# A change to a kernel

A Trainium2 kernel in raw Bass. Each change is traced through the code before it is run; then its result is given, and at the end why.

## The inputs

From the reference program:

~~~python
kernel_name = 'mk_xattn_ffn_d1_seqx_r8_7290b5'
~~~

The reference program's inputs, by name, type and shape:

~~~text
x: float32 [64, 64, 128]
ctx_1024: float32 [64, 64, 128]
L0_xattn_ln_g: float32 [128]
L0_xattn_ln_b: float32 [128]
L0_xattn_cln_g: float32 [128]
L0_xattn_cln_b: float32 [128]
L0_xattn_Wq: float32 [128, 1024]
L0_xattn_Wkv: float32 [128, 128]
L0_xattn_Wo: float32 [1024, 128]
L0_xattn_Wff1: float32 [128, 1024]
L0_xattn_Wff2: float32 [512, 128]
L0_ffn_ln1_g: float32 [128]
L0_ffn_ln1_b: float32 [128]
L0_ffn_ln2_g: float32 [128]
L0_ffn_ln2_b: float32 [128]
L0_ffn_wq: float32 [128, 128]
L0_ffn_bq: float32 [128]
L0_ffn_wk: float32 [128, 128]
L0_ffn_bk: float32 [128]
L0_ffn_wv: float32 [128, 128]
L0_ffn_bv: float32 [128]
L0_ffn_wo: float32 [128, 128]
L0_ffn_bo: float32 [128]
L0_ffn_gate_w: float32 [128, 8]
L0_ffn_gate_b: float32 [8]
L0_ffn_w1: float32 [8, 128, 512]
L0_ffn_b1: float32 [8, 512]
L0_ffn_w2: float32 [8, 512, 128]
L0_ffn_b2: float32 [8, 128]
~~~

## The kernel

This version passes the check below. Parts that the changes do not touch are left out, as marked.

~~~python
from contextlib import ExitStack
import concourse.bass as bass
from concourse import mybir
from concourse.alu_op_type import AluOpType as ALU
F32 = mybir.dt.float32
I32 = mybir.dt.int32
ACT = mybir.ActivationFunctionType
AX_X = mybir.AxisListType.X
P = 128
SEQ = 64
PER_TILE = P // SEQ
TILES = 4
GT = TILES * P
GB = GT // SEQ
HEADS = 16
HP = HEADS // 2
D1 = 64
D2 = P // HEADS
FF = 512
FC = FF // P
EXPERTS = 8
BLOCK = 128
BA = BLOCK // P
WIDE = 128
EPS = 1e-5
SCALE1 = float(D1) ** -0.5
SCALE2 = float(D2) ** -0.5
LN_G, LN_B, CLN_G, CLN_B, LN1_G, LN1_B, LN2_G, LN2_B, BQ, BK = range(10)
EW1, EW2, EB1, EB2, EN = 0, FF, FF + FC * P, FF + FC * P + FC, FF + FC * P + FC + P
RN, RT, RI, ROW = 0, P, 2 * P, 2 * P + 1
SLOTS = 6
def psum_uses(attn1, attn2, prepare, route):
    uses = []
# ... lines 34 to 39 left out
    if attn1:
        uses += [f"Q{h}" for h in range(1, HP)]
    for p in range(TILES):
        if attn1 and p:
            uses += [f"o1a{p - 1}", f"o1b{p - 1}"]
        if attn2 and p == 0:
            uses += ["H", "k2", "q2", "v2a", "v2b"]
        if attn1:
            uses += [f"fh{p}", f"fg{p}"]
        if attn2 and p:
            uses += [f"o2{p - 1}"]
    if attn1:
# ... lines 52 to 64 left out
    placed, bank = [], 0
    for name in uses:
        placed.append((name, bank))
        if not (attn1 and name in (f"o2{TILES - 1}", "O", "P")):
            bank = 1 - bank
    return placed
MIDDLE_VECTOR_STEPS = 41
class Step:
    def __init__(self, g, attn1, attn2, prepare, route, before):
        self.g, self.attn1, self.attn2, self.prepare, self.route = g, attn1, attn2, prepare, route
        self.uses = psum_uses(attn1, attn2, prepare, route)
        self.used = [before(0), before(1)]
    def bank(self, name):
        return dict(self.uses)[name]
    def full(self, name):
        bank = self.bank(name)
        return self.used[bank] + [n for n, b in self.uses if b == bank].index(name) + 1
    def item1(self, p):
        return TILES * self.g + p
    def item2(self, p):
        return TILES * (self.g - 1) + p
def wait(engine, semaphore, value):
    if isinstance(value, int) and value <= 0:
        return
    engine.wait_ge(semaphore, value)
def build(nc, x, ctx_in, wq1, wk1, wv1, wo1, wff1, wff2, wq2, wk2, wv2, wo2, vectors, bv, bo, gate_w,
# ... lines 91 to 97 left out
    sorted_in = nc.dram_tensor("sorted_in", [idle_at + BLOCK, ROW], F32, kind="Internal").ap()
    es = ExitStack()
    with es:
        def sb(name, shape, dt=F32):
            return es.enter_context(nc.sbuf_tensor(name, shape, dt))
        def ps(name, shape):
            return es.enter_context(nc.psum_tensor(name, shape, F32))
        def sem(name):
            return es.enter_context(nc.semaphore(name))
# ... lines 107 to 147 left out
        prob2 = sb("prob2", [P, HEADS, SEQ])
        pT1 = sb("pT1", [P, HP, P])
        pT2 = sb("pT2", [P, HP, P])
# ... lines 151 to 154 left out
        hnT = sb("hnT", [P, GT])
        q2T = sb("q2T", [P, GT])
        k2T = sb("k2T", [P, GT])
        v2block = sb("v2block", [P, GB, HP + WIDE // (PER_TILE * 2 * D2) - 1, 2, D2])
        kspread = sb("kspread", [P, 2, PER_TILE, HEADS, SEQ])
        o2 = sb("o2", [P, TILES, P])
        o2T = q2T
        h2T = hnT
        max1 = sb("max1", [P, HEADS])
        max2 = sb("max2", [P, HEADS])
        sum1 = sb("sum1", [P, HEADS])
        sum2 = sb("sum2", [P, HEADS])
        inv1 = sb("inv1", [P, HEADS])
        inv2 = sb("inv2", [P, HEADS])
        rows_out = sb("rows_out", [P, TILES, ROW])
        logits = sb("logits", [P, TILES, EXPERTS])
        chosen_wide = sb("chosen_wide", [P, WIDE])
# ... lines 172 to 196 left out
        def from_buffer(buffer, at, shape):
            names = "abcd"[:len(buffer.shape) - 1]
            flat = buffer[:].rearrange(f"p {' '.join(names)} -> p ({' '.join(names)})")
            if len(shape) == 1:
                return flat[:, at:at + shape[0]]
            return flat[:, at:at + shape[0] * shape[1]].rearrange("p (a b) -> p a b", a=shape[0])
# ... lines 203 to 210 left out
        shared = [ps(f"shared{i}", [P, GT]) for i in range(2)]
# ... lines 212 to 225 left out
        dve_done = sem("dve_done")
        bank_full = [sem(f"bank_full{i}") for i in range(2)]
        bank_free = [sem(f"bank_free{i}") for i in range(2)]
# ... lines 229 to 233 left out
        score2_full = sem("score2_full")
        score2_free = sem("score2_free")
        exp2_done = sem("exp2_done")
        inv2_ready = sem("inv2_ready")
        prob2_ready = sem("prob2_ready")
        tr_full = sem("tr_full")
        tr_free = sem("tr_free")
        tanh_done = sem("tanh_done")
# ... lines 242 to 245 left out
        positions_ready = sem("positions_ready")
# ... lines 247 to 260 left out
        FIRST = dict(attn1=True, attn2=False, prepare=True, route=False)
        SECOND = dict(attn1=True, attn2=True, prepare=True, route=False)
        MID = dict(attn1=True, attn2=True, prepare=True, route=True)
        LAST = dict(attn1=True, attn2=True, prepare=False, route=True)
        DRAIN = dict(attn1=False, attn2=True, prepare=False, route=True)
        ROUTE = dict(attn1=False, attn2=False, prepare=False, route=True)
        def in_bank(kind, b):
            return sum(bank == b for _, bank in psum_uses(**kind))
        def first_step():
            return Step(0, before=lambda b: 1, **FIRST)
        def second_step():
            return Step(1, before=lambda b: 1 + in_bank(FIRST, b), **SECOND)
        def at_middle(g, b):
            return 1 + in_bank(FIRST, b) + in_bank(SECOND, b) + (g - 2) * in_bank(MID, b)
        def middle_step(g):
            return Step(g, before=lambda b: at_middle(g, b), **MID)
        def last_step():
            return Step(groups - 1, before=lambda b: at_middle(groups - 1, b), **LAST)
        def drain_step():
            return Step(groups, before=lambda b: at_middle(groups - 1, b) + in_bank(LAST, b), **DRAIN)
        def route_step():
            return Step(groups + 1, before=lambda b: at_middle(groups - 1, b) + in_bank(LAST, b)
                        + in_bank(DRAIN, b), **ROUTE)
        def wait_read(engine, s, name):
            engine.wait_ge(bank_free[s.bank(name)], s.full(name))
        def group_rows(rows, g):
            return rows[:, bass.ds(g * TILES, TILES), :] if not isinstance(g, int) else \
                rows[:, g * TILES:(g + 1) * TILES, :]
        def run_pipeline(engine, body):
            body(first_step())
            body(second_step())
            with engine.Fori(2, groups - 1) as g:
                body(middle_step(g))
            body(last_step())
            body(drain_step())
            body(route_step())
        def transposes_before(s):
            if isinstance(s.g, int) and s.g == 0:
                return 0
            return TILES + (s.g - 1) * 2 * TILES
# ... lines 301 to 311 left out
        def tr_index(s, which, p):
            return transposes_before(s) + tr_order[(s.attn1, s.attn2)].index((which, p))
        def mid_bank(slot, c):
            at = c // 2 * GT + c % 2 * BLOCK
            return (score1, score2)[slot][:].rearrange("p h j -> p (h j)")[:, at:at + BLOCK]
        def turned_bank(slot):
            return transposed[:].rearrange("p h c -> p (h c)")[:, slot % 2 * GT:slot % 2 * GT + BLOCK]
        def y_bank(slot):
            return shared[slot % 2][:, 0:BLOCK]
        block = es.enter_context(nc.Block())
        WEIGHTS_IN = 16 * 16
        def for_blocks(engine, run):
            for s in range(SLOTS):
                run(s, s, 1)
            with engine.Fori(1, blocks // SLOTS) as i:
                for slot in range(SLOTS):
                    run(SLOTS * i + slot, slot, i + 1)
            for s in range(blocks // SLOTS * SLOTS, blocks):
                run(s, s % SLOTS, s // SLOTS + 1)
        def put_filling(engine, some):
            engine.wait_ge(filling_at_ready, 1)
            for e in some:
                at = engine.value_load(filling_at[0:1, e:e + 1], min_val=0, max_val=idle_at - BLOCK)
                engine.dma_start(sorted_in[bass.ds(at, BLOCK), :].rearrange("(p a) d -> p a d", p=P),
                                 filling[:]).then_inc(filled, 16)
# ... lines 337 to 364 left out
            def load_block(s, slot, nth):
                wait(sp, y_ready, s - SLOTS + 1)
                at = sp.value_load(block_at_i[0:1, bass.ds(s, 1)], min_val=0, max_val=idle_at)
                sp.dma_start(block_rows[slot], sorted_in[bass.ds(at, BLOCK), :].rearrange(
                    "(p a) d -> p a d", p=P)).then_inc(block_in[slot], 16)
# ... lines 370 to 377 left out
        def _(pool):
            steps = [0]
            def step(ins):
                steps[0] += 1
                ins.then_inc(const_step, 1)
                pool.wait_ge(const_step, steps[0])
            nc.gpsimd.memset(ident[:], 0.0)
            nc.gpsimd.memset(head_mask[:], 1.0)
# ... lines 386 to 391 left out
            nc.gpsimd.memset(chosen_wide[:], 0.0)
            nc.gpsimd.memset(gw_s[:], 0.0)
            step(nc.gpsimd.memset(below[:], 1.0))
            step(nc.gpsimd.affine_select(out=ident[:], in_=ident[:], compare_op=ALU.not_equal, fill=1.0,
                                         base=0, pattern=[[-1, P]], channel_multiplier=1))
            step(nc.gpsimd.affine_select(out=head_mask[:], in_=head_mask[:], compare_op=ALU.is_ge, fill=0.0,
                                         base=0, pattern=[[-D2, HEADS]], channel_multiplier=1))
# ... lines 399 to 413 left out
            def spread(s, p):
                for b in range(PER_TILE):
                    at = (PER_TILE * p + b) * SEQ
                    ins = nc.gpsimd.tensor_tensor(
                        kspread[:, p % 2, b], k2T[:, None, at:at + SEQ].to_broadcast([P, HEADS, SEQ]),
                        head_mask[:, :, None].to_broadcast([P, HEADS, SEQ]), ALU.mult)
                ins.then_inc(spread_ready, 1)
            def normalise(prob, inv, inv_ready, count, ready):
                pool.wait_ge(inv_ready, count + 1)
                nc.gpsimd.tensor_tensor(prob[:], prob[:], inv[:, :, None].to_broadcast([P, HEADS, SEQ]),
                                        ALU.mult).then_inc(ready, 1)
            def inverse_root(which, n, ready, count, done):
                pool.wait_ge(ready, count)
                nc.gpsimd.tensor_tensor(rstd[which][:, 0:n], var[which][:, 0:n], minus_half[:, 0:n],
                                        ALU.pow).then_inc(done, 1)
            for turn, n in ((1, 2 * TILES), (2, TILES)):
                inverse_root("next", n, next_var_ready, turn, next_rstd_ready)
            def scatter(s):
                for t in range(TILES):
                    nc.gpsimd.indirect_dma_start(
                        out=sorted_in, out_offset=bass.IndirectOffsetOnAxis(ap=position_i[:, t:t + 1], axis=0),
                        in_=rows_out[:, t, :], in_offset=None).then_inc(scattered, 16)
            def body(s):
                if not (s.attn1 or s.attn2):
                    pool.wait_ge(positions_ready, groups)
                    scatter(s)
                    return
                if s.attn2:
                    for turn in (1, 2):
                        inverse_root("rows", TILES, var_ready, 3 * (s.g - 1) + turn, rstd_ready)
                    wait_read(pool, s, "k2")
                    spread(s, 0)
                for p in range(TILES):
                    if s.attn2 and p:
                        normalise(prob2, inv2, inv2_ready, s.item2(p - 1), prob2_ready)
                    if s.prepare and p in (1, 3):
                        inverse_root("next", 2 * TILES if p == 1 else TILES, next_var_ready,
                                     2 * (s.g + 1) + (p + 1) // 2, next_rstd_ready)
                    if s.attn1:
                        normalise(prob1, inv1, inv1_ready, s.item1(p), prob1_ready)
                    if s.attn2 and p + 1 < TILES:
                        if p:
                            pool.wait_ge(score2_full, s.item2(p - 1) + 1)
                        spread(s, p + 1)
                if s.attn2:
                    if s.route:
                        pool.wait_ge(positions_ready, s.g - 1)
                    normalise(prob2, inv2, inv2_ready, s.item2(TILES - 1), prob2_ready)
                    if s.route:
                        scatter(s)
                    inverse_root("rows", TILES, var_ready, 3 * s.g, rstd_ready)
            run_pipeline(pool, body)
            def block_out(s, slot, nth):
                pool.wait_ge(block_in[slot], 16 * nth)
                pool.wait_ge(expert_w_ready, s + 1)
                wait(pool, y_ready, s)
                rest = block_rows[slot][:, :, RT:RT + P]
                nc.gpsimd.tensor_tensor(rest, rest, expert_w[slot][:, None, EB2:EB2 + P].to_broadcast([P, BA, P]),
                                        ALU.add).then_inc(rest_ready, 1)
                if not (isinstance(s, int) and s == 0):
                    store(s - 1, (slot - 1) % SLOTS)
            def store(s, slot):
                for a in range(BA):
                    nc.gpsimd.indirect_dma_start(
                        out=out, out_offset=bass.IndirectOffsetOnAxis(ap=token_i[:, slot, a:a + 1], axis=0),
                        in_=y_rows[slot][:, a, :], in_offset=None, bounds_check=tokens - 1,
                        oob_is_err=False).then_inc(out_stored[slot], 16)
            for_blocks(pool, block_out)
            pool.wait_ge(y_ready, blocks)
            store(blocks - 1, (blocks - 1) % SLOTS)
        @block.scalar
        def _(act):
            def take(s, name):
                act.wait_ge(bank_full[s.bank(name)], s.full(name))
                return shared[s.bank(name)]
            def affine(to, bank, gain, bias):
                return nc.scalar.activation(to[:], bank[:], ACT.Identity, bias=vec[:, bias:bias + 1],
                                            scale=vec[:, gain:gain + 1])
            def free(s, name, ins):
                ins.then_inc(bank_free[s.bank(name)], 1)
            def copy_out(which, to, s, p):
                act.wait_ge(tr_full, tr_index(s, which, p) + 1)
                nc.scalar.copy(to[:, 0:HP // 2, :], transposed[:, 0:HP // 2, :])
                nc.scalar.copy(to[:, HP // 2:, :], transposed[:, HP // 2:, :]).then_inc(tr_free, 1)
            def out1(s, p):
                for b in range(PER_TILE):
                    bank = take(s, f"o1{'ab'[b]}{p}")
                    at = p * P + b * SEQ
                    free(s, f"o1{'ab'[b]}{p}",
                         nc.scalar.copy(oT[:, :, at:at + SEQ], bank[:].rearrange("p (h i) -> p h i", h=HP)))
            def out2(s, p):
                bank = take(s, f"o2{p}")[:, 0:PER_TILE * P].rearrange("p (h b c) -> p h b c", h=HP, b=PER_TILE)
                to = o2[:, p, :].rearrange("p (h c) -> p h c", h=HP)
                nc.scalar.copy(to[0:SEQ], bank[0:SEQ, :, 0, :])
                free(s, f"o2{p}", nc.scalar.copy(to[SEQ:P], bank[SEQ:P, :, 1, :]))
            def normed(src, dst, at):
                for t in range(TILES):
                    last = nc.scalar.activation(dst[:, t, :], src[:, t, :], ACT.Identity,
                                                bias=shift_n["next"][:, at + t:at + t + 1],
                                                scale=rstd["next"][:, at + t:at + t + 1])
                return last
            def next_once(g):
                act.wait_ge(next_shift_ready, 2 * g + 1)
                normed(group_rows(x_s, g), xh, 0).then_inc(x_once, 1)
            def next_context(g):
                normed(group_rows(c_s, g), ch, TILES).then_inc(next_rows, 1)
            def next_twice(g):
                act.wait_ge(next_shift_ready, 2 * g + 2)
                normed(xh, xh, 0).then_inc(next_rows, 1)
            next_once(0)
            next_context(0)
            next_twice(0)
            act.wait_ge(weights_in, WEIGHTS_IN)
            act.wait_ge(const_ready, 1)
            for b, (to, gain, bias) in enumerate(((xnT, LN_G, LN_B), (cnT, CLN_G, CLN_B))):
                act.wait_ge(bank_full[b], 1)
                affine(to, shared[b], gain, bias).then_inc(bank_free[b], 1)
            act.wait_ge(rows_in, 32)
            def tanh(s, p):
                bank = take(s, f"fg{p}")
                nc.scalar.activation(tanh_g[:], bank[:], ACT.Tanh, scale=0.5).then_inc(tanh_done, 1)
            def route_in(s):
                bank = take(s, "R")[:, 0:2 * WIDE].rearrange("p (w n) -> p w n", w=2)
                free(s, "R", nc.scalar.copy(rank_count[:].rearrange("p w t e -> p w (t e)"),
                                            bank[:, :, 0:TILES * EXPERTS]))
            def body(s):
# ... lines 540 to 555 left out
                        free(s, f"Q{h}", nc.scalar.copy(qT[:, h, :], take(s, f"Q{h}")[:]))
                for p in range(TILES):
                    if s.attn1 and p:
                        out1(s, p - 1)
                    if s.attn1 and p:
                        tanh(s, p)
                    if s.attn2 and p == 0:
                        free(s, "H", affine(hnT, take(s, "H"), LN1_G, LN1_B))
                    if s.attn1:
                        act.wait_ge(score1_free, s.item1(p) + 1)
                        nc.scalar.activation(prob1[:], prob1[:], ACT.Exp, scale=SCALE1).then_inc(exp1_done, 1)
                    if s.attn2 and p == 0:
# ... lines 568 to 572 left out
                        copy_out("1", pT1, s, p)
                    if s.attn2 and p:
                        copy_out("2", pT2, s, p - 1)
                    if s.attn2:
                        act.wait_ge(score2_free, s.item2(p) + 1)
                        nc.scalar.activation(prob2[:], prob2[:], ACT.Exp, scale=SCALE2).then_inc(exp2_done, 1)
                    if s.attn2 and p:
                        out2(s, p - 1)
                    if s.attn1 and p:
                        copy_out("1", pT1, s, p)
                    if s.prepare and p == 1:
                        next_once(s.g + 1)
                    if s.prepare and p == 2:
                        next_context(s.g + 1)
                    if s.prepare and p == 3:
                        next_twice(s.g + 1)
                if s.attn1:
                    out1(s, TILES - 1)
                if s.attn2:
                    copy_out("2", pT2, s, TILES - 1)
                if s.attn2:
                    out2(s, TILES - 1)
                    free(s, "O", nc.scalar.copy(o2T[:], take(s, "O")[:]))
                if s.attn1:
                    free(s, "W", nc.scalar.copy(yT[:], take(s, "W")[:]))
# ... lines 598 to 605 left out
            def expert_weights(s, slot):
                wait(act, y_ready, s - SLOTS + 1)
                e = act.value_load(block_expert_i[0:1, bass.ds(s, 1)], min_val=0, max_val=EXPERTS - 1)
                nc.scalar.copy(expert_w[slot], expert_all[:, bass.ds(e, 1), :].rearrange("p e n -> p (e n)")).then_inc(
                    expert_w_ready, 1)
            def turned_in(s, slot):
                act.wait_ge(block_turned, s + 1)
                nc.scalar.activation(blockT[slot % 2], turned_bank(slot), ACT.Identity,
                                     bias=vec[:, LN2_B:LN2_B + 1], scale=vec[:, LN2_G:LN2_G + 1]).then_inc(block_T, 1)
            def block_ahead(s, slot, nth):
                if not (isinstance(s, int) and s >= blocks - 1):
                    turned_in(s + 1, (slot + 1) % SLOTS)
                if not (isinstance(s, int) and s >= blocks - 2):
                    expert_weights(s + 2, (slot + 2) % SLOTS)
            act.wait_ge(blocks_ready, 1)
            act.wait_ge(experts_in, 32)
            expert_weights(0, 0)
# ... lines 623 to 626 left out
        def _(dve):
            count = {"base": 0, "n": 0}
            def step(ins):
                count["n"] += 1
                ins.then_inc(dve_done, 1)
                dve.wait_ge(dve_done, count["base"] + count["n"])
            def statistics(which, tiles_of_rows, ready, count):
                for t, rows in enumerate(tiles_of_rows):
                    last = nc.vector.bn_stats(stat[which][:, t, :], rows)
                step(last)
                nc.vector.memset(carrier[:], 0.0)
                for t in range(len(tiles_of_rows)):
                    last = nc.vector.bn_aggr(mv[which][:, t, :], stat[which][:, t, :])
                step(last)
                n = len(tiles_of_rows)
                nc.vector.tensor_scalar(var[which][:, 0:n], mv[which][:, 0:n, 1], EPS, None, ALU.add).then_inc(ready, 1)
                dve.wait_ge(ready, count)
            def tiles_in(rows):
                return [rows[:, t, :] for t in range(TILES)]
            def norm(src, dst, count):
                statistics("rows", tiles_in(src), var_ready, count)
                dve.wait_ge(rstd_ready, count)
                for t in range(TILES):
                    last = nc.vector.tensor_scalar(dst[:, t, :], src[:, t, :], mv["rows"][:, t, 0:1],
                                                   rstd["rows"][:, t:t + 1], ALU.subtract, ALU.mult)
                return last
            def next_shift(n, count):
                dve.wait_ge(next_rstd_ready, count)
                nc.vector.scalar_tensor_tensor(out=shift_n["next"][:, 0:n], in0=mv["next"][:, 0:n, 0], scalar=-1.0,
                                               in1=rstd["next"][:, 0:n], op0=ALU.mult,
                                               op1=ALU.mult).then_inc(next_shift_ready, 1)
                dve.wait_ge(next_shift_ready, count)
            def next_first(g):
                statistics("next", tiles_in(group_rows(x_s, g)) + tiles_in(group_rows(c_s, g)), next_var_ready,
                           2 * g + 1)
            def next_second(g):
                dve.wait_ge(x_once, g + 1)
                dve.wait_ge(next_rows, 2 * g + 1)
                statistics("next", tiles_in(xh), next_var_ready, 2 * g + 2)
            def less_max(score, mx, prob, free_sem):
                step(nc.vector.reduce_max(mx[:], score[:], AX_X))
                nc.vector.tensor_tensor(prob[:], score[:], mx[:, :, None].to_broadcast([P, HEADS, SEQ]),
                                        ALU.subtract).then_inc(free_sem, 1)
            def invert_sum(prob, sm, inv, ready):
                step(nc.vector.reduce_sum(sm[:], prob[:], AX_X))
                nc.vector.reciprocal(inv[:], sm[:]).then_inc(ready, 1)
            dve.wait_ge(rows0_in, 32)
            next_first(0)
# ... lines 675 to 677 left out
            dve.wait_ge(weights_in, WEIGHTS_IN)
            nc.vector.tensor_scalar(wff2_s[:], wff2_s[:], 0.5, None, ALU.mult).then_inc(half_w, 1)
            dve.wait_ge(rows_in, 32)
            dve.wait_ge(const_ready, 1)
            def values2_in(s):
                for half, name in enumerate(("v2a", "v2b")):
                    dve.wait_ge(bank_full[s.bank(name)], s.full(name))
                    bank = shared[s.bank(name)][:].rearrange("p (b h c d) -> p b h c d", b=GB // 2, h=HP, c=2)
                    bias = bv_s[:].rearrange("p (h c d) -> p h c d", h=HP, c=2)
                    to = v2block[:, half * GB // 2:(half + 1) * GB // 2, 0:HP]
                    for c in range(2):
                        rows = slice(c * SEQ, (c + 1) * SEQ)
                        for b in range(GB // 2):
                            last = nc.vector.tensor_tensor(to[rows, b, :, c, :], bank[rows, b, :, c, :],
                                                           bias[rows, :, c, :], ALU.add)
                    last.then_inc(bank_free[s.bank(name)], 1)
            def gated(s, p):
                dve.wait_ge(tanh_done, s.item1(p) + 1)
                fg, fh = s.bank(f"fg{p}"), s.bank(f"fh{p}")
                ins = nc.vector.scalar_tensor_tensor(out=tanh_g[:], in0=tanh_g[:], scalar=1.0,
                                                     in1=shared[fg][:], op0=ALU.add, op1=ALU.mult)
                ins.then_inc(bank_free[fg], 1)
                wait_read(dve, s, f"fg{p}")
                ins = nc.vector.tensor_tensor(ffT[:, p, :], tanh_g[:], shared[fh][:], ALU.mult)
                ins.then_inc(bank_free[fh], 1)
            def choose():
                over = lmax[:, :, None].to_broadcast([P, TILES, EXPERTS])
                step(nc.vector.reduce_max(lmax[:], logits[:], AX_X))
                step(nc.vector.tensor_tensor(chosen, logits[:], over, ALU.is_equal))
                step(nc.vector.tensor_tensor(chosen, chosen, first_wins[:, None, :].to_broadcast([P, TILES, EXPERTS]),
                                             ALU.mult))
                step(nc.vector.reduce_max(lmax[:], chosen, AX_X))
                nc.vector.tensor_tensor(chosen, chosen, over, ALU.is_equal).then_inc(chosen_ready, 1)
            def positions(s):
                wait_read(dve, s, "R")
                dve.wait_ge(chosen_ready, s.g - 1)
                for t in range(TILES):
                    step(nc.vector.tensor_tensor(next_at[:, t + 1], next_at[:, t], rank_count[:, 1, t], ALU.add))
                step(nc.vector.tensor_tensor(spots[:], next_at[:, 0:TILES], rank_count[:, 0], ALU.add))
                step(nc.vector.tensor_tensor(spots[:], spots[:], chosen, ALU.mult))
                step(nc.vector.reduce_sum(position[:], spots[:], AX_X))
                nc.vector.tensor_copy(position_i[:], position[:]).then_inc(positions_ready, 1)
                step(nc.vector.tensor_copy(next_at[:, 0], next_at[:, TILES]))
            def body(s):
# ... lines 722 to 724 left out
                if s.attn2:
                    g = s.g - 1
                    dve.wait_ge(bank_full[s.bank("Y")], s.full("Y"))
                    ins = nc.vector.tensor_tensor(x1[:], group_rows(x_s, g),
                                                  shared[s.bank("Y")][:].rearrange("p (t d) -> p t d", t=TILES),
                                                  ALU.add)
                    ins.then_inc(bank_free[s.bank("Y")], 1)
                    wait_read(dve, s, "Y")
                    step(norm(x1, z, 3 * g + 1))
# ... lines 734 to 736 left out
                for p in range(TILES):
# ... lines 738 to 753 left out
                    if s.attn2:
                        dve.wait_ge(score2_full, s.item2(p) + 1)
                        less_max(score2, max2, prob2, score2_free)
                        dve.wait_ge(exp2_done, s.item2(p) + 1)
                        invert_sum(prob2, sum2, inv2, inv2_ready)
                    if s.prepare and p == 0:
                        next_first(s.g + 1)
                    if s.prepare and p == 1:
                        next_shift(2 * TILES, 2 * s.g + 3)
                    if s.prepare and p == 2:
                        next_second(s.g + 1)
                if s.attn2:
                    g = s.g - 1
                    dve.wait_ge(bank_full[s.bank("P")], s.full("P"))
                    ins = nc.vector.tensor_tensor(z[:], z[:], shared[s.bank("P")][:].rearrange(
                        "p (t d) -> p t d", t=TILES), ALU.add)
                    ins.then_inc(bank_free[s.bank("P")], 1)
                    wait_read(dve, s, "P")
                    wait(dve, scattered, 16 * TILES * (s.g - 1))
# ... lines 773 to 775 left out
                    nc.vector.tensor_tensor(rows_out[:, :, RT:RT + P], x1[:], z[:], ALU.add)
                    dve.wait_ge(bank_full[s.bank("L")], s.full("L"))
                    nc.vector.tensor_tensor(
                        logits[:], shared[s.bank("L")][:, 0:TILES * EXPERTS].rearrange("p (t e) -> p t e", t=TILES),
                        gb_s[:, None, :].to_broadcast([P, TILES, EXPERTS]), ALU.add).then_inc(
                            bank_free[s.bank("L")], 1)
                    wait_read(dve, s, "L")
# ... lines 783 to 826 left out
            def output(s, slot):
                dve.wait_ge(rest_ready, s + 1)
                dve.wait_ge(y_full, s + 1)
                nc.vector.tensor_tensor(y_rows[slot], y_bank(slot).rearrange("p (a d) -> p a d", a=BA),
                                        block_rows[slot][:, :, RT:RT + P], ALU.add).then_inc(y_ready, 1)
# ... lines 832 to 834 left out
        def _(pe):
            def claim(s, name):
                b = s.bank(name)
                wait(pe, bank_free[b], s.full(name) - 1)
                return shared[b]
            def done(s, name, ins):
                ins.then_inc(bank_full[s.bank(name)], 1)
            def turn(bank, rows):
                for t in range(TILES):
                    last = nc.tensor.transpose(bank[:, t * P:(t + 1) * P], rows[:, t, :], ident[:])
                return last
            def mm(to, lhsT, rhs, start=True, stop=True):
                return nc.tensor.matmul(to, lhsT, rhs, start=start, stop=stop)
            def rows_twice(to, T, b, w):
                for half in range(2):
                    last = mm(to[half * SEQ:(half + 1) * SEQ], T[:, b * SEQ:(b + 1) * SEQ], w)
                return last
            def scores1(s, p):
                wait(pe, score1_free, s.item1(p))
                for h in range(HP):
                    if p == 0 and h >= HP - 2:
                        wait_read(pe, s, f"Q{h}")
                    for b in range(PER_TILE):
                        at = p * P + b * SEQ
                        last = mm(score1[b * SEQ:(b + 1) * SEQ, 2 * h:2 * h + 2, :], qT[:, h, at:at + SEQ],
                                  kblock[:, PER_TILE * p + b])
                last.then_inc(score1_full, 1)
            def scores2(s, p):
                wait(pe, score2_free, s.item2(p))
                pe.wait_ge(spread_ready, s.item2(p) + 1)
                for half in range(2):
                    for b in range(PER_TILE):
                        at = p * P + b * SEQ
                        hs = slice(half * HEADS // 2, (half + 1) * HEADS // 2)
                        last = mm(score2[b * SEQ:(b + 1) * SEQ, hs, :], q2T[:, at:at + SEQ],
                                  kspread[:, p % 2, b, hs, :])
                last.then_inc(score2_full, 1)
            def turn_probs(which, s, p):
                prob, ready, item = (prob1, prob1_ready, s.item1(p)) if which == "1" else \
                    (prob2, prob2_ready, s.item2(p))
                pe.wait_ge(ready, item + 1)
                wait(pe, tr_free, tr_index(s, which, p))
                for h in range(HP):
                    last = nc.tensor.transpose(transposed[:, h, :], prob[:, 2 * h:2 * h + 2, :], ident[:])
                last.then_inc(tr_full, 1)
            def values1(s, p):
                pe.wait_ge(tr_free, tr_index(s, "1", p) + 1)
                for b in range(PER_TILE):
                    name = f"o1{'ab'[b]}{p}"
                    bank = claim(s, name)
                    done(s, name, mm(bank[:], vblock[:, PER_TILE * p + b], pT1[:, :, b * SEQ:(b + 1) * SEQ]))
            def values2(s, p):
                pe.wait_ge(tr_free, tr_index(s, "2", p) + 1)
                bank = claim(s, f"o2{p}")
                own = PER_TILE * 2 * D2
                for h in range(HP):
                    last = mm(bank[:, h * own:h * own + WIDE], pT2[:, h, :],
                              v2block[:, PER_TILE * p:PER_TILE * (p + 1), h:h + WIDE // own].rearrange(
                                  "p b h c d -> p h b (c d)"))
                done(s, f"o2{p}", last)
            pe.wait_ge(const_ready, 1)
            pe.wait_ge(next_rows, 2)
            for b, rows in enumerate((xh, ch)):
                turn(shared[b], rows).then_inc(bank_full[b], 1)
            pe.wait_ge(weights_in, WEIGHTS_IN)
            pe.wait_ge(half_w, 1)
            def body(s):
                def ranks():
                    pe.wait_ge(chosen_ready, s.g - 1)
                    bank = claim(s, "R")
                    mm(bank[:, 0:WIDE], below[:], chosen_wide[:])
                    done(s, "R", mm(bank[:, WIDE:2 * WIDE], ones[:, 0:P], chosen_wide[:]))
                if s.attn2:
                    if not s.attn1:
                        for b in range(2):
                            pe.wait_ge(bank_free[b], s.used[b])
                    done(s, "Y", turn(claim(s, "Y"), yT[:].rearrange("p (t d) -> p t d", t=TILES)))
                if s.attn1:
                    for b in range(2):
                        pe.wait_ge(bank_free[b], s.used[b])
                    done(s, "K", mm(claim(s, "K")[:], wk1_s[:].rearrange("p a d -> p (a d)"), cnT[:]))
                    bank = claim(s, "V")
# ... lines 917 to 928 left out
                def project2():
                    pe.wait_ge(hn_ready, s.g)
                    done(s, "H", turn(claim(s, "H"), hn))
                    wait_read(pe, s, "H")
                    done(s, "k2", mm(claim(s, "k2")[:], wk2_s[:], hnT[:]))
                    done(s, "q2", mm(claim(s, "q2")[:], wq2_s[:], hnT[:]))
                    for half, name in enumerate(("v2a", "v2b")):
                        bank = claim(s, name)
                        for b in range(GB // 2):
                            last = rows_twice(bank[:, b * P:(b + 1) * P], hnT, half * GB // 2 + b, wv2_s[:])
                        done(s, name, last)
                for p in range(TILES):
                    if s.attn1:
                        scores1(s, p)
                        if p:
                            values1(s, p - 1)
                    if s.attn2 and p == 0:
                        project2()
                    if s.attn1:
                        for name, at in ((f"fh{p}", 0), (f"fg{p}", FF)):
                            done(s, name, mm(claim(s, name)[:], wff1_s[:, at + p * P:at + (p + 1) * P], xnT[:]))
                    if s.attn2 and p:
                        turn_probs("2", s, p - 1)
                    if s.attn2:
                        if p == 0:
                            for name in ("v2a", "v2b"):
                                wait_read(pe, s, name)
                        scores2(s, p)
                        if p:
                            values2(s, p - 1)
                    if s.attn1:
                        turn_probs("1", s, p)
                if s.attn1:
                    values1(s, TILES - 1)
                if s.attn2:
                    turn_probs("2", s, TILES - 1)
                def w_part(chunks):
                    if s.attn1:
                        for c in chunks:
                            lhsT, rhs = (wff2_s[:, c, :], ffT[:, c, :]) if c < FC else \
                                (wo1_s[:, c - FC, :], oT[:, c - FC, :])
                            last = mm(shared[s.bank("W")][:], lhsT, rhs, start=(c == 0), stop=(c == FC + HP - 1))
                        if chunks[-1] == FC + HP - 1:
                            done(s, "W", last)
# ... lines 973 to 982 left out
                if s.attn2:
                    wait_read(pe, s, f"o2{TILES - 1}")
                    done(s, "O", turn(claim(s, "O"), o2))
                w_part(range(FC + 2, FC + 4))
# ... lines 987 to 1008 left out
            def turn_block(s, slot, nth):
                pe.wait_ge(block_in[slot], 16 * nth)
                wait(pe, block_T, s - 1)
                for a in range(BA):
                    last = nc.tensor.transpose(turned_bank(slot)[:, a * P:(a + 1) * P], block_rows[slot][:, a, RN:RN + P],
                                               ident[:])
                last.then_inc(block_turned, 1)
            def output(s, slot):
                wait(pe, y_ready, s - 1)
                w = expert_w[slot]
                for a in range(BA):
                    for c in range(FC):
                        if a == 0:
                            pe.wait_ge(mid_ready, FC * s + c + 1)
                        last = mm(y_bank(slot)[:, a * P:(a + 1) * P], mid[slot % 2][:, c, a * P:(a + 1) * P],
                                  w[:, EW2 + c * P:EW2 + (c + 1) * P], start=(c == 0), stop=(c == FC - 1))
                last.then_inc(y_full, 1)
# ... lines 1026 to 1041 left out
def kernel(**inputs):
# ... lines 1043 to 1064 left out
    for name, v in laid.items():
        v = np.ascontiguousarray(v)
        arrays[f"in_{name}"] = v
        args.append(nc.dram_tensor(f"in_{name}", v.shape, mybir.dt.from_np(v.dtype), kind="ExternalInput").ap())
    args.append(nc.dram_tensor("out_x", arrays["in_x"].shape, F32, kind="ExternalOutput").ap())
# ... lines 1070 to 1073 left out
~~~

## The check

Each version is built for the chip and then run in the instruction-level simulator with its race detector on. The run must end, and the outputs must be finite and agree with the reference within bounds. A version can fail by a data race, a semaphore race, a deadlock, NaN or inf, wrong values, a read of memory that it has not written, or a refusal by the build. The simulator fills memory that was never written with NaN and refuses most reads of bytes that still belong to an earlier tile.

## Change 1, to the kernel above

~~~diff
--- before.py
+++ after.py
@@ -22,6 +22,7 @@
 BLOCK = 128
 BA = BLOCK // P
 WIDE = 128
+PAIRS = 3
 EPS = 1e-5
 SCALE1 = float(D1) ** -0.5
 SCALE2 = float(D2) ** -0.5
@@ -40,12 +41,12 @@
     if attn1:
         uses += [f"Q{h}" for h in range(1, HP)]
     for p in range(TILES):
-        if attn1 and p:
-            uses += [f"o1a{p - 1}", f"o1b{p - 1}"]
         if attn2 and p == 0:
             uses += ["H", "k2", "q2", "v2a", "v2b"]
         if attn1:
-            uses += [f"fh{p}", f"fg{p}"]
+            uses += [f"fg{p}", f"fh{p}"]
+        if attn1 and p:
+            uses += [f"o1a{p - 1}", f"o1b{p - 1}"]
         if attn2 and p:
             uses += [f"o2{p - 1}"]
     if attn1:
@@ -155,7 +156,7 @@
         hnT = sb("hnT", [P, GT])
         q2T = sb("q2T", [P, GT])
         k2T = sb("k2T", [P, GT])
-        v2block = sb("v2block", [P, GB, HP + WIDE // (PER_TILE * 2 * D2) - 1, 2, D2])
+        v2block = sb("v2block", [P, GB, HP + PAIRS - 1, 2, D2 + 1])
         kspread = sb("kspread", [P, 2, PER_TILE, HEADS, SEQ])
         o2 = sb("o2", [P, TILES, P])
         o2T = q2T
@@ -163,9 +164,8 @@
         max1 = sb("max1", [P, HEADS])
         max2 = sb("max2", [P, HEADS])
         sum1 = sb("sum1", [P, HEADS])
-        sum2 = sb("sum2", [P, HEADS])
         inv1 = sb("inv1", [P, HEADS])
-        inv2 = sb("inv2", [P, HEADS])
+        inv2 = sb("inv2", [P, 2, HEADS])
         rows_out = sb("rows_out", [P, TILES, ROW])
         logits = sb("logits", [P, TILES, EXPERTS])
         chosen_wide = sb("chosen_wide", [P, WIDE])
@@ -234,8 +234,6 @@
         score2_full = sem("score2_full")
         score2_free = sem("score2_free")
         exp2_done = sem("exp2_done")
-        inv2_ready = sem("inv2_ready")
-        prob2_ready = sem("prob2_ready")
         tr_full = sem("tr_full")
         tr_free = sem("tr_free")
         tanh_done = sem("tanh_done")
@@ -392,6 +390,8 @@
             nc.gpsimd.memset(chosen_wide[:], 0.0)
             nc.gpsimd.memset(gw_s[:], 0.0)
             step(nc.gpsimd.memset(below[:], 1.0))
+            for c in range(2):
+                step(nc.gpsimd.memset(v2block[c * SEQ:(c + 1) * SEQ, :, 0:HP, c, D2:D2 + 1], 1.0))
             step(nc.gpsimd.affine_select(out=ident[:], in_=ident[:], compare_op=ALU.not_equal, fill=1.0,
                                          base=0, pattern=[[-1, P]], channel_multiplier=1))
             step(nc.gpsimd.affine_select(out=head_mask[:], in_=head_mask[:], compare_op=ALU.is_ge, fill=0.0,
@@ -444,23 +444,20 @@
                     wait_read(pool, s, "k2")
                     spread(s, 0)
                 for p in range(TILES):
-                    if s.attn2 and p:
-                        normalise(prob2, inv2, inv2_ready, s.item2(p - 1), prob2_ready)
                     if s.prepare and p in (1, 3):
                         inverse_root("next", 2 * TILES if p == 1 else TILES, next_var_ready,
                                      2 * (s.g + 1) + (p + 1) // 2, next_rstd_ready)
+                    if s.route and p == TILES - 1:
+                        pool.wait_ge(positions_ready, s.g - 1)
                     if s.attn1:
                         normalise(prob1, inv1, inv1_ready, s.item1(p), prob1_ready)
+                    if s.route and p == TILES - 1:
+                        scatter(s)
                     if s.attn2 and p + 1 < TILES:
                         if p:
                             pool.wait_ge(score2_full, s.item2(p - 1) + 1)
                         spread(s, p + 1)
                 if s.attn2:
-                    if s.route:
-                        pool.wait_ge(positions_ready, s.g - 1)
-                    normalise(prob2, inv2, inv2_ready, s.item2(TILES - 1), prob2_ready)
-                    if s.route:
-                        scatter(s)
                     inverse_root("rows", TILES, var_ready, 3 * s.g, rstd_ready)
             run_pipeline(pool, body)
             def block_out(s, slot, nth):
@@ -501,11 +498,6 @@
                     at = p * P + b * SEQ
                     free(s, f"o1{'ab'[b]}{p}",
                          nc.scalar.copy(oT[:, :, at:at + SEQ], bank[:].rearrange("p (h i) -> p h i", h=HP)))
-            def out2(s, p):
-                bank = take(s, f"o2{p}")[:, 0:PER_TILE * P].rearrange("p (h b c) -> p h b c", h=HP, b=PER_TILE)
-                to = o2[:, p, :].rearrange("p (h c) -> p h c", h=HP)
-                nc.scalar.copy(to[0:SEQ], bank[0:SEQ, :, 0, :])
-                free(s, f"o2{p}", nc.scalar.copy(to[SEQ:P], bank[SEQ:P, :, 1, :]))
             def normed(src, dst, at):
                 for t in range(TILES):
                     last = nc.scalar.activation(dst[:, t, :], src[:, t, :], ACT.Identity,
@@ -530,6 +522,8 @@
                 affine(to, shared[b], gain, bias).then_inc(bank_free[b], 1)
             act.wait_ge(rows_in, 32)
             def tanh(s, p):
+                if p:
+                    wait_read(act, s, f"fh{p - 1}")
                 bank = take(s, f"fg{p}")
                 nc.scalar.activation(tanh_g[:], bank[:], ACT.Tanh, scale=0.5).then_inc(tanh_done, 1)
             def route_in(s):
@@ -556,8 +550,6 @@
                         free(s, f"Q{h}", nc.scalar.copy(qT[:, h, :], take(s, f"Q{h}")[:]))
                 for p in range(TILES):
                     if s.attn1 and p:
-                        out1(s, p - 1)
-                    if s.attn1 and p:
                         tanh(s, p)
                     if s.attn2 and p == 0:
                         free(s, "H", affine(hnT, take(s, "H"), LN1_G, LN1_B))
@@ -573,25 +565,24 @@
                         copy_out("1", pT1, s, p)
                     if s.attn2 and p:
                         copy_out("2", pT2, s, p - 1)
+                    if s.attn1 and p:
+                        out1(s, p - 1)
                     if s.attn2:
                         act.wait_ge(score2_free, s.item2(p) + 1)
                         nc.scalar.activation(prob2[:], prob2[:], ACT.Exp, scale=SCALE2).then_inc(exp2_done, 1)
-                    if s.attn2 and p:
-                        out2(s, p - 1)
                     if s.attn1 and p:
                         copy_out("1", pT1, s, p)
                     if s.prepare and p == 1:
                         next_once(s.g + 1)
                     if s.prepare and p == 2:
                         next_context(s.g + 1)
-                    if s.prepare and p == 3:
-                        next_twice(s.g + 1)
+                if s.attn2:
+                    copy_out("2", pT2, s, TILES - 1)
                 if s.attn1:
                     out1(s, TILES - 1)
-                if s.attn2:
-                    copy_out("2", pT2, s, TILES - 1)
-                if s.attn2:
-                    out2(s, TILES - 1)
+                if s.prepare:
+                    next_twice(s.g + 1)
+                if s.attn2:
                     free(s, "O", nc.scalar.copy(o2T[:], take(s, "O")[:]))
                 if s.attn1:
                     free(s, "W", nc.scalar.copy(yT[:], take(s, "W")[:]))
@@ -684,13 +675,28 @@
                     dve.wait_ge(bank_full[s.bank(name)], s.full(name))
                     bank = shared[s.bank(name)][:].rearrange("p (b h c d) -> p b h c d", b=GB // 2, h=HP, c=2)
                     bias = bv_s[:].rearrange("p (h c d) -> p h c d", h=HP, c=2)
-                    to = v2block[:, half * GB // 2:(half + 1) * GB // 2, 0:HP]
+                    to = v2block[:, half * GB // 2:(half + 1) * GB // 2, 0:HP, :, 0:D2]
                     for c in range(2):
                         rows = slice(c * SEQ, (c + 1) * SEQ)
                         for b in range(GB // 2):
                             last = nc.vector.tensor_tensor(to[rows, b, :, c, :], bank[rows, b, :, c, :],
                                                            bias[rows, :, c, :], ALU.add)
                     last.then_inc(bank_free[s.bank(name)], 1)
+            def out2(s, p):
+                dve.wait_ge(bank_full[s.bank(f"o2{p}")], s.full(f"o2{p}"))
+                bank = shared[s.bank(f"o2{p}")][:, 0:HP * PER_TILE * 2 * (D2 + 1)].rearrange(
+                    "p (h b c d) -> p h b c d", h=HP, b=PER_TILE, c=2)
+                inv = inv2[:, p % 2].rearrange("p (h c) -> p h c", h=HP)
+                to = o2[:, p, :].rearrange("p (h c d) -> p h c d", h=HP, c=2)
+                for b in range(PER_TILE):
+                    rows = slice(b * SEQ, (b + 1) * SEQ)
+                    last = nc.vector.reciprocal(inv[rows], bank[rows, :, b, :, D2])
+                step(last)
+                for b in range(PER_TILE):
+                    rows = slice(b * SEQ, (b + 1) * SEQ)
+                    last = nc.vector.tensor_tensor(to[rows], bank[rows, :, b, :, 0:D2],
+                                                   inv[rows][:, :, :, None].to_broadcast([SEQ, HP, 2, D2]), ALU.mult)
+                last.then_inc(bank_free[s.bank(f"o2{p}")], 1)
             def gated(s, p):
                 dve.wait_ge(tanh_done, s.item1(p) + 1)
                 fg, fh = s.bank(f"fg{p}"), s.bank(f"fh{p}")
@@ -698,6 +704,7 @@
                                                      in1=shared[fg][:], op0=ALU.add, op1=ALU.mult)
                 ins.then_inc(bank_free[fg], 1)
                 wait_read(dve, s, f"fg{p}")
+                dve.wait_ge(bank_full[fh], s.full(f"fh{p}"))
                 ins = nc.vector.tensor_tensor(ffT[:, p, :], tanh_g[:], shared[fh][:], ALU.mult)
                 ins.then_inc(bank_free[fh], 1)
             def choose():
@@ -754,8 +761,8 @@
                     if s.attn2:
                         dve.wait_ge(score2_full, s.item2(p) + 1)
                         less_max(score2, max2, prob2, score2_free)
-                        dve.wait_ge(exp2_done, s.item2(p) + 1)
-                        invert_sum(prob2, sum2, inv2, inv2_ready)
+                        if p:
+                            out2(s, p - 1)
                     if s.prepare and p == 0:
                         next_first(s.g + 1)
                     if s.prepare and p == 1:
@@ -763,6 +770,7 @@
                     if s.prepare and p == 2:
                         next_second(s.g + 1)
                 if s.attn2:
+                    out2(s, TILES - 1)
                     g = s.g - 1
                     dve.wait_ge(bank_full[s.bank("P")], s.full("P"))
                     ins = nc.vector.tensor_tensor(z[:], z[:], shared[s.bank("P")][:].rearrange(
@@ -871,7 +879,7 @@
                 last.then_inc(score2_full, 1)
             def turn_probs(which, s, p):
                 prob, ready, item = (prob1, prob1_ready, s.item1(p)) if which == "1" else \
-                    (prob2, prob2_ready, s.item2(p))
+                    (prob2, exp2_done, s.item2(p))
                 pe.wait_ge(ready, item + 1)
                 wait(pe, tr_free, tr_index(s, which, p))
                 for h in range(HP):
@@ -886,10 +894,10 @@
             def values2(s, p):
                 pe.wait_ge(tr_free, tr_index(s, "2", p) + 1)
                 bank = claim(s, f"o2{p}")
-                own = PER_TILE * 2 * D2
+                own = PER_TILE * 2 * (D2 + 1)
                 for h in range(HP):
-                    last = mm(bank[:, h * own:h * own + WIDE], pT2[:, h, :],
-                              v2block[:, PER_TILE * p:PER_TILE * (p + 1), h:h + WIDE // own].rearrange(
+                    last = mm(bank[:, h * own:(h + PAIRS) * own], pT2[:, h, :],
+                              v2block[:, PER_TILE * p:PER_TILE * (p + 1), h:h + PAIRS].rearrange(
                                   "p b h c d -> p h b (c d)"))
                 done(s, f"o2{p}", last)
             pe.wait_ge(const_ready, 1)
@@ -940,12 +948,10 @@
                 for p in range(TILES):
                     if s.attn1:
                         scores1(s, p)
-                        if p:
-                            values1(s, p - 1)
                     if s.attn2 and p == 0:
                         project2()
                     if s.attn1:
-                        for name, at in ((f"fh{p}", 0), (f"fg{p}", FF)):
+                        for name, at in ((f"fg{p}", FF), (f"fh{p}", 0)):
                             done(s, name, mm(claim(s, name)[:], wff1_s[:, at + p * P:at + (p + 1) * P], xnT[:]))
                     if s.attn2 and p:
                         turn_probs("2", s, p - 1)
@@ -954,14 +960,16 @@
                             for name in ("v2a", "v2b"):
                                 wait_read(pe, s, name)
                         scores2(s, p)
-                        if p:
-                            values2(s, p - 1)
+                    if s.attn1 and p:
+                        values1(s, p - 1)
+                    if s.attn2 and p:
+                        values2(s, p - 1)
                     if s.attn1:
                         turn_probs("1", s, p)
+                if s.attn2:
+                    turn_probs("2", s, TILES - 1)
                 if s.attn1:
                     values1(s, TILES - 1)
-                if s.attn2:
-                    turn_probs("2", s, TILES - 1)
                 def w_part(chunks):
                     if s.attn1:
                         for c in chunks:
~~~

### Trace

1. The hunks, in order.
- `PAIRS = 3` added.
- `psum_uses`: `fg` before `fh`, `o1a/o1b{p-1}` after them; banks and `full` counts move.
- `v2block` becomes `[P, 8, 10, 2, 9]`; `sum2` goes; `inv2` becomes `[P, 2, 16]`.
- `inv2_ready`, `prob2_ready` go.
- GpSimd: ones memset into `v2block[..., D2]`; `normalise(prob2…)` goes; `scatter` and its `positions_ready` wait move into p = 3.
- ScalarE: `out2` goes; `tanh` waits for `fh{p-1}` read; `out1` moves after `copy_out("2")`; tail reordered; `next_twice` after the loop.
- VectorE: `values2_in` writes `0:D2`; new `out2` (bank `o2{p}`, `inv2`, `o2`); `gated` waits `bank_full[fh]`; the `exp2_done` wait and `invert_sum(prob2…)` are replaced by `out2`.
- TensorE: `turn_probs("2")` waits `exp2_done`; `values2` widths; `values1`/`values2` move; tail swapped.

2. Shapes. `own` = 2·2·9 = 36; each matmul writes 108 columns; h = 7 ends at 360 ≤ 512. `h:h+3` reaches pair 9 of 10. The moving pattern is h(3), b(2), (c d)(18), three free dims as before, now 108 elements. Each `mm` has `start=True`; by the Trainium skill, "PSUM — Partial Sum Buffer", matmuls write in issue order and such a matmul overwrites, so h+1 replaces the spill of h and 0:288 holds each pair's own result. `out2` reads 8·36 = 288 columns. The reciprocal reads one PSUM input; the multiply has one PSUM and one SBUF input, both at partition 0 or 64. `step(last)` orders reciprocal before multiply. Legal.

3. Who writes `v2block`? The values `0:D2` for rows c by `values2_in`, the ones by the new memset, each followed by `step`, after the stepped memset of `below`. The off-diagonal part and pairs 8, 9 depend on lines 386–391, left out. `step(last)` count: `invert_sum` had four steps per group, `out2` has four calls with one step each, so `MIDDLE_VECTOR_STEPS = 41` stands.

4. PSUM order against TensorE issue: H, k2, q2, v2a, v2b, fg0, fh0, then fg1, fh1, o1a0, o1b0, o2_0, matching the new list. Banks alternate, so a claim waits for the free of the use two places back.
- p = 1: fg1 waits fg0's free, fh1 waits fh0's free (both `gated(0)`), o1a0 waits fg1's, o1b0 fh1's, o2_0 o1a0's.
- p = 2: fg2 waits o1b0's free (`out1(0)`), fh2 waits o2_0's free (VectorE `out2(0)`).
- Tail lines 52–64 and 973–982 are left out.

5. Deadlock in the loop? TensorE p = 1: `scores1(1)`, fg1, fh1, `turn_probs("2",0)` (needs `exp2_done` 1 and ScalarE's `copy_out("1",0)`), `scores2(1)`, `values1(0)` (needs `gated(1)`, after `tanh(1)`, first in ScalarE's p = 1), `values2(0)` (needs `copy_out("2",0)` and `out1(0)`). ScalarE: tanh(1), exp1(1), `copy_out("2",0)`, `out1(0)`, exp2(1). `out1(0)` needs `gated(1)`, exp2(1) needs `less_max(score2)` for p = 1, and `out2(0)` follows that. `gated`'s place is in lines 738–753, left out; fh{p}'s free was needed before o2{p-1} or the next use in the old order too, but its position is not visible. If it stands before the attn2 block no cycle forms. The tail order of transposes is now 2 then values1, ScalarE `copy_out("2",3)` then `out1(3)`: consistent.

6. `tanh_g`: tanh(p) overwrites what `gated(p-1)`'s last multiply reads; `wait_read(act, s, f"fh{p - 1}")` closes this. `gated` reads `fh`, now filled after `fg`; the new `bank_full[fh]` wait covers it.

7. Removed waits around `prob2`. Old chain: VectorE waited `exp2_done`, GpSimd normalised, TensorE transposed. Question: is the write by `less_max(score2…)` for p ordered after the transpose of `prob2` for p−1? It waits `score2_full` item+1, raised by `scores2(s, p)`, which TensorE issues after `turn_probs("2", s, p - 1)`; matmuls complete in program order per the Trainium skill, "TensorE: Matmul & The Clock Gate". That transpose waited `exp2_done`, so Exp(p−1) is also before the write. For p = 0 the previous step's tail transpose precedes `scores2`. Exp(p) waits `score2_free`. Closed.

8. `pT2` and `pT1`. `copy_out("2", p-1)` waits `tr_full` of `turn_probs("2", p-1)` in iteration p; `values2(p-2)` was issued in iteration p−1, earlier. `copy_out("1", p)` follows `turn_probs("1", p)`, issued after `values1(p-1)`. Tail: `turn_probs("2",3)` follows `values2(2)`. Ordered.

9. `o2`, `inv2`. `turn(…, o2)` waits `wait_read(pe, s, "o2{3}")`, raised by VectorE's last multiply; earlier `out2` writes have their own increments on `bank_free`, passed by later claims. The next group's `out2(p)` writes after `bank_full` of `o2{p}`, a matmul after that turn. `inv2` alternates by `p % 2`; the reciprocal of p+2 is separated from the multiply of p by the `step` of `out2(p+1)`. `o2T = q2T` is written after `take("O")`, behind `scores2(3)`.

10. The moved `scatter`. It reads `rows_out`, `position_i` after `positions_ready ≥ g-1`. VectorE rewrites `rows_out` after `wait(dve, scattered, 16·4·(g-1))`, unchanged. Is `positions(s)` issued before anything needing GpSimd's p = 3 work? The wait now precedes `normalise(prob1, 3)`; `positions` sits in a left-out part. It needs "R"; if it lay in VectorE's tail behind "P", which needs o2_3 and `prob1_ready` 4, it would hang. In the old code the same wait preceded `normalise(prob2, 3)`, which fed o2_3 and "P", so `positions` lies before "P". Its exact place against `out2(2)` is unseen; `out2(2)` needs only `values2(2)`, issued before `turn_probs("1",3)`, so no cycle through it. `out2(3)` needs GpSimd's normalise(3); `positions` before it holds unless it sits after the printed tail start, and the printed lines between the loop and "P" show none. In DRAIN (`attn1` false) the scatter still runs at p = 3.

11. `next_twice(g+1)` after the loop: waits `next_shift_ready` 2g+4, raised by a `next_shift` that is not in the printed VectorE loop, so in lines 738–753 or 773–775. It rewrites `xh` after `next_second` read it, ordered through that chain. ScalarE now does `copy_out("2",3)` and `out1(3)` first, which only loosens the dependency; "O" and "W" were behind it already.

12. WAR on `v2block` across groups: `values2_in` waits `bank_full` of v2a, issued after the previous `values2(3)`. `values2(0)` follows `wait_read` of v2a/v2b. Numerics: Exp of score minus max lies in (0,1], the sum ≥ 1, division after the product equals the old result.

13. Weighing. No printed line gives a certain fault. The riskiest new access is `less_max`'s write of `prob2` without the `exp2_done` wait, closed by `dve.wait_ge(score2_full, s.item2(p) + 1)` behind `turn_probs("2", s, p - 1)`. The remaining risk is a hang through the unseen places of `gated` and `positions`. The forecast is a pass.

Verdict before the run: it passes the check (chance of passing: 77 in 100).

### Result

The version passed the check.

## Why change 1 passed

A near version failed with a data race:

~~~text
RaceCondition: Single-core race (core 0)
WRITE(inv2) without proper synchronization with prior op READ(inv2) which is DVE instruction #1212, but this WRITE is only synchronized with DVE instructions through #1211.
Prior Instruction I-3015 : DVE TensorTensor wait:S[dve_done]>=312 out=[dt.float32@o2_set+256:[[512, 64], [1, 128]]] in=[dt.float32@shared1_set:[[512, 64], [36, 8], [9, 2], [1, 8]], dt.float32@inv2_set:[[16, 64], [1, 16], [0, 8]]] op=AluOpType.mult 
Current Instruction I-3018 : DVE Reciprocal wait:S[bank_full0]>=170 out=[dt.float32@inv2_set:[[16, 64], [1, 16]]] in=[dt.float32@shared0_set+8:[[512, 64], [36, 8], [9, 2]]] 
~~~

From that version to this one:

~~~diff
--- before.py
+++ after.py
@@ -166,5 +166,5 @@
         sum1 = sb("sum1", [P, HEADS])
         inv1 = sb("inv1", [P, HEADS])
-        inv2 = sb("inv2", [P, HEADS])
+        inv2 = sb("inv2", [P, 2, HEADS])
         rows_out = sb("rows_out", [P, TILES, ROW])
         logits = sb("logits", [P, TILES, EXPERTS])
@@ -687,5 +687,5 @@
                 bank = shared[s.bank(f"o2{p}")][:, 0:HP * PER_TILE * 2 * (D2 + 1)].rearrange(
                     "p (h b c d) -> p h b c d", h=HP, b=PER_TILE, c=2)
-                inv = inv2[:].rearrange("p (h c) -> p h c", h=HP)
+                inv = inv2[:, p % 2].rearrange("p (h c) -> p h c", h=HP)
                 to = o2[:, p, :].rearrange("p (h c d) -> p h c d", h=HP, c=2)
                 for b in range(PER_TILE):
~~~

The most fragile new buffer is `inv2`, written and read only by VectorE inside `out2`. `step(last)` orders the reciprocals before the multiplies, but the last multiply only increments `bank_free`, and no `step` follows it.

The near version had `inv = inv2[:]`, one slot for all tiles. Its message names the pair: Reciprocal I-3018 writes partitions 0 to 63 of `inv2` while the multiply I-3015, DVE instruction #1212, reads them, and the write is synchronized only through #1211. The ids, three apart, fit back-to-back calls with only the second multiply and a wait between: `o2_set+256` is tile 2, so these are `out2(s, 2)` at the end of p = 3, then `out2(s, TILES - 1)`. The step is likely `DRAIN`, where `attn1` is false and no claim between the two uses waits for the free of `o22`.

The rule is read off the message: on VectorE a same-engine write after a read needs a wait or an explicit drain. The Trainium skill, "VectorE: DVE Perf Modes", measures same-engine read-after-write only, so harm on a chip is not run.

`inv = inv2[:, p % 2]` on the `[P, 2, HEADS]` buffer puts calls 2 and 3 in slots 0 and 1. A slot returns two calls later, behind `bank_full` of `o2{p}`. Banks alternate in the loop, so TensorE claims the use two places on, fh{p+1} where `attn1` holds, in the same bank, only after `o2{p-1}` is freed by its last multiply, and later uses follow in queue order. The intervening `step` also covers it.

The trace in hindsight. The forecast was right. Step 9 decided it: `inv2` alternating by `p % 2` is the line whose absence raced in the near version. Step 13 ranked `prob2` as riskiest; the evidence points to `inv2`.

Step 11 holds, and the count 2g+4 is right. It could have been narrower: that `next_shift` follows `next_second` at p = 2, and in the kernel before the change `next_twice` stood ahead of the tail `copy_out` that "P" needs, so only lines 738–753 can hold it.

Steps 3, 5 and 10 rested on left-out lines. The pass settles them for the simulator: the off-diagonal part of `v2block` is initialised, the step count of 41 stands, and `gated` and `positions` form no cycle.

To carry over. When a small VectorE scratch buffer is written and read in a helper that can run twice in a row, check that the next call's write uses another slot or comes after a wait on an increment from the earlier read or a later VectorE compute instruction, or after an explicit drain; queue order on one engine did not satisfy the race detector here.
